# A change to a kernel

A Trainium2 kernel in raw Bass. Each change is traced through the code before it is run; then its result is given, and at the end why.

## The inputs

From the reference program:

~~~python
kernel_name = 'mk_cond_resid_d4_seqx_r4_27de65'
~~~

The reference program's inputs, by name, type and shape:

~~~text
x: float32 [8, 256, 1024]
condB_codebook: float32 [8]
itok_B_0_7: int32 [8]
itok_B_0_23: int32 [8]
itok_B_0_15: int32 [8]
L0_cond_weight: float32 [1024, 1024]
L0_cond_scale_log: float32 [1024, 8, 1]
L0_cond_lora_A: float32 [64, 1024]
L0_cond_lora_B: float32 [1024, 64]
L1_cond_W: float32 [1024, 1024]
L1_cond_Wr: float32 [8, 1024]
L1_cond_A: float32 [8, 16, 1024]
L1_cond_B: float32 [8, 1024, 16]
L2_cond_W: float32 [1024, 1024]
L2_cond_b: float32 [1024]
L2_cond_lora_As: float32 [32, 1024, 16]
L2_cond_lora_Bs: float32 [32, 16, 1024]
L3_cond_weight: float32 [16, 1024, 1024]
~~~

## The kernel

This version passes the check below. Parts that the changes do not touch are left out, as marked.

~~~python
from contextlib import ExitStack
import concourse.bass as bass
from concourse import mybir
F32 = mybir.dt.float32
F32R = mybir.dt.float32r
I32 = mybir.dt.int32
ALU = mybir.AluOpType
ACT = mybir.ActivationFunctionType
AX_X = mybir.AxisListType.X
P = 128
D = 1024
KT = D // P
NB = 8
# ... lines 14 to 17 left out
R1 = 16
ER = NE * R1
R0 = 64
R2 = 16
NL = 8
U0 = D
A0 = U0 + NB * R2
EC = A0 + ER + NE
EW = EC + R2
TW = ER + NE + R2
SLOT = [7 if i == 1 else 3 + i // 2 if i % 2 else i // 2 for i in range(NB)]
TILE_AT = [A0, A0 - R2]
A_AT, WR_AT, NOW_AT = [0, R2], [ER, R2 + ER], [ER + NE, 0]
LEFT = [(0, 384), (384, 512), (896, 256)]
RIGHT = [(0, 384), (384, 512), (896, 392)]
assert sum(LEFT[2]) == A0 and sum(RIGHT[2]) == EC
# ... lines 34 to 40 stand in the diff
ROUNDS = LEVELS + 5
CHUNKS = ([(0, m, c) for c in range(3) for m in range(2)] + [(0, m, c) for m in range(2, KT) for c in range(3)]
          + [(1, m, c) for m in range(KT) for c in ((2, 0, 1) if m == KT - 1 else (0, 1, 2))])
N1 = 3 * KT
TILE_DONE = [max(n for n, (s, m, _) in enumerate(CHUNKS) if (s, m) == divmod(i, KT)) + 1 for i in range(2 * KT)]
# ... lines 46 to 55 stand in the diff
    beats = iter([("beat", p, r) for p in range(PAIRS) for r in range(ROUNDS)])
    def some(n):
# ... lines 58 to 70 stand in the diff
        plan += [("w1", m + 1) if m + 1 < KT else ("w0", 0)]
        done = [("f", n) for n in range(3 * m - 3, 3 * m)]
        for n, beat in enumerate(some(ROUNDS_IN[m])):
            plan += done[n:n + 1] + [beat]
        plan += done[ROUNDS_IN[m]:]
    for c in range(3):
        plan += [("e1", c, kk) for kk in range(3)] + [("f", chunk_number(0, KT - 1, c)), ("e1", c, 3)]
    plan += [("w0", 1)] + some(ROUNDS_IN[KT])
    for m in range(1, KT):
        if m + 1 < KT:
            plan += [("w0", m + 1)]
        plan += [("f", N1 + 3 * m - 3 + i) for i in range(3)] + some(ROUNDS_IN.get(KT + m, 0))
        if m == 4:
            plan += [("lbias",)]
        if m == 6:
            plan += [("x", i) for i in range(4)]
    for c in (2, 0, 1):
        plan += [("e2", c, kk) for kk in range(3)] + [("f", chunk_number(1, KT - 1, c)), ("e2", c, 3)]
        plan += [("banks", chunk_number(1, KT - 1, c))]
    return plan
def build(nc, x, cb, lang, id2, id3, w0, scale_log, lora_a, lora_bt, w1, wrt, at, bcat,
          w2t, b, las, lbs, w3t, y):
    plan = phase1_plan()
    with ExitStack() as ctx:
        def sb(name, shape, dt):
            return ctx.enter_context(nc.sbuf_tensor(name, shape, dt))
        def sem(name):
            return ctx.enter_context(nc.semaphore(name))
        with ExitStack() as whole:
            def place(name, shape):
                return whole.enter_context(nc.sbuf_tensor(name, shape, F32))
            e_lo_w = place("e_both_w", [P, 2, KT, EW])[:, 1, :, :]
            mid_w = place("e_mid_w", [P, KT * EC + R2 * 2])
            w0_w = place("w0_w", [P, KT, D])
            ring_lo_w = place("ring_lo_w", [P, 4, 512])
            xraw = place("xraw", [P, 2, D])
        e_both = sb("e_both", [P, 2, KT, EW], F32R)
        mid = sb("e_mid", [P, KT * EC + R2 * 2], F32R)
        x_both = sb("x_both", [P, KT, D], F32R)
        ring_lo = sb("ring_lo", [P, 4, 512], F32R)
        x_pair = sb("x_pair", [P, 2, D], F32R)
        ring_hi = sb("ring_hi", [P, 4, 512], F32R)
        raw = sb("raw", [P, RAW, D], F32)
        tmp = sb("tmp", [P, 4, 512], F32)
        bc_hi = sb("bc_hi", [P, D], F32R)
        bc_lo = sb("bc_lo", [P, D], F32R)
# ... lines 117 to 120 left out
        ident = sb("ident", [P, P], F32)
# ... lines 122 to 126 left out
        thr = sb("thr", [P, NL], F32)
# ... lines 128 to 133 left out
        ids_sb = sb("ids_sb", [1, 2, NB], I32)
# ... lines 135 to 138 left out
        ps = ctx.enter_context(nc.psum_tensor("ps", [P, 8, 512], F32))
# ... lines 140 to 150 left out
        h2_tok = scales[:, :, :, :].rearrange("p a k e -> p (a k e)").rearrange("p (t c) -> p t c", t=4)
        gt_hi, gt_lo = bc_hi[:, 0:TG], bc_lo[:, 0:TG]
        bs_half = [bc_hi[0:96, TG:D], bc_lo[0:96, TG:D]]
        stack_b, stack_a, stack_al = bc_hi, bc_lo, x_pair[:, 1, :]
        acc = [tmp[:, 2 * i:2 * i + 2, :].rearrange("p a c -> p (a c)") for i in range(2)]
        def ring(of, i):
            return of[:, 2 * (i % 2):2 * (i % 2) + 2, :].rearrange("p a (c t) -> p (a c) t", t=P)
        def delta_of(p):
            return raw[:, 2 * (p % 2):2 * (p % 2) + 2, :].rearrange("p a (c t) -> p (a c) t", t=2 * P)
        bcat_up = e_mid[:, 7, 0:D].rearrange("p (k t) -> p k t", t=P)
        bcat_down = e_mid[:, 6, 0:D].rearrange("p (k t) -> p k t", t=P)
        bcat_raw = e_mid_w[:, 6, 0:D].rearrange("p (k t) -> p k t", t=P)
        def w1_raw(m):
            return w0_w[:, 6 + m % 2, :].rearrange("p (k t) -> p k t", t=P)
        def w0_raw(m):
            return w0_w[:, m, :].rearrange("p (k t) -> p k t", t=P)
# ... lines 167 to 174 stand in the diff
        s_w2 = [sem(f"s_w2_{i}") for i in range(9)]
        s_as = sem("s_as")
        s_a = sem("s_a")
        s_w1 = [sem(f"s_w1_{i}") for i in range(2)]
        s_w0 = [sem(f"s_w0_{m}") for m in range(KT)]
        s_w1_first = sem("s_w1_first")
        first_up = sem("first_up")
# ... lines 182 to 189 stand in the diff
        bcat_hi = sem("bcat_hi")
        bcat_lo = sem("bcat_lo")
        w2_diag = sem("w2_diag")
        w2_hi = sem("w2_hi")
        w2_lo = sem("w2_lo")
        as_hi = sem("as_hi")
        as_lo = sem("as_lo")
        a_hi = sem("a_hi")
        a_lo = sem("a_lo")
        ring_diag = sem("ring_diag")
        ring_up = sem("ring_up")
        ring_down = sem("ring_down")
        br_mm = sem("br_mm")
        br_up = sem("br_up")
        br_down = sem("br_down")
# ... lines 205 to 215 left out
        s_ident = sem("s_ident")
# ... lines 217 to 236 left out
        gt_done = sem("gt_done")
        part_done = sem("part_done")
        tok_done = sem("tok_done")
        h2_clear = sem("h2_clear")
        h2_tok_done = sem("h2_tok_done")
        h2t_mm = sem("h2t_mm")
        h2_hi_done = sem("h2_hi_done")
        h2_done = sem("h2_done")
        x3_mm = sem("x3_mm")
        x3_hi_done = sem("x3_hi_done")
        x3_done = sem("x3_done")
        y_mm = sem("y_mm")
        y_free = sem("y_free")
        y_even = sem("y_even")
        y_odd = sem("y_odd")
# ... lines 252 to 257 stand in the diff
        def w2_piece(c, kk):
            c0, w = LEFT[c]
            return slice(2 * kk, KT if c == 2 else 2 * kk + 2), slice(c0, min(c0 + w, D))
        def w2_diagonals(c, kk):
            return [k for k in range(KT) if CHUNK_OF[k] == c and (c == 2 or k // 2 == kk) and k != DVE_DIAG]
        def w2_diag_count(c, kk):
            order = [(i, j) for i in range(3) for j in W2_ORDER[i]]
            return sum(len(w2_diagonals(*piece)) for piece in order[:order.index((c, kk)) + 1])
        def step_of(p, r, i):
            return 2 * (ROUNDS * p + r) + i + 1
        def add_of(p, level, i):
            return 2 * ((LEVELS - 1) * p + level - 1) + i + 1
        def load_w2(queue, c, kk):
            ks, cols = w2_piece(c, kk)
# ... lines 272 to 277 stand in the diff
                if m >= 2:
                    sp.wait_ge(ring_down, m - 1)
                sp.dma_start(w1_raw(m), w1[:, m * P:(m + 1) * P].rearrange("(k p) c -> p k c", p=P)
                             ).then_inc(s_w1[m % 2], 16)
# ... lines 282 to 287 stand in the diff
            for kk in W2_ORDER[0][2:]:
                load_w2(sp, 0, kk)
            sp.dma_start(bcat_raw, bcat.rearrange("p (k t) -> p k t", t=P)).then_inc(s_bcat, 16)
# ... lines 291 to 303 stand in the diff
            for i in range(NB):
                a = sp.value_load(ids_sb[0:1, 0, i:i + 1], min_val=0, max_val=las.shape[0] - 1)
                sp.dma_start(as_raw[:, SLOT[i] * P:(SLOT[i] + 1) * P],
                             las[bass.ds(a, 1)].rearrange("a p c -> p (a c)")).then_inc(s_as, 16)
            load_w1(2)
            sp.dma_start(a_raw, at.rearrange("p (k t) -> p k t", t=P)).then_inc(s_a, 16)
            load_w0(2)
            load_w0(3)
            sp.dma_start(wr_raw[:, :, :], wrt).then_inc(s_a, 16)
            sp.dma_start(lang_i[:, :], lang.rearrange("(o n) -> o n", o=1).to_broadcast([P, NB])
                         ).then_inc(s_small, 16)
            sp.dma_start(bias_col[:, :], b).then_inc(s_small, 16)
            for m in range(3, KT):
                load_w1(m)
                if m == 3:
                    sp.wait_ge(as_lo, 1)
                    load_w0(4)
                if m == 4:
                    sp.wait_ge(a_lo, 2)
                    load_w0(5)
            for m in (6, 7):
                sp.wait_ge(ring_down, m + 1)
                load_w0(m)
            def load_x(g, i):
                sp.wait_ge(x_lo_done, 4 * g + i + 1)
                sp.dma_start(xraw[:, i % 2, :], x[bass.ds(g, 1), :, i * D:(i + 1) * D]
                             .rearrange("g p c -> p (g c)")).then_inc(s_x[i % 2], 16)
            def load_w3(g, j, k):
                slot = k % RAW
                a = sp.value_load(ids_sb[0:1, 1, bass.ds(2 * g + j, 1)], min_val=0,
                                  max_val=w3t.shape[0] - 1)
                sp.wait_ge(w3_lo, 2 * (16 * g + 8 * j + k + 1))
                sp.dma_start(raw[:, slot, :], w3t[bass.ds(a, 1), k * P:(k + 1) * P, :]
                             .rearrange("a p c -> p (a c)")).then_inc(s_w3[slot], 16)
            def load_bs(g):
                for j in range(2):
                    a = sp.value_load(ids_sb[0:1, 0, bass.ds(2 * g + j, 1)], min_val=0,
                                      max_val=lbs.shape[0] - 1)
                    sp.wait_ge(bs_done, 2 * (g + 1))
                    for c in range(3):
                        sp.dma_start(bs_raw[32 * c + R2 * j:32 * c + R2 * (j + 1), :],
# ... lines 345 to 357 left out
                        load_x(g + 1, 2 + k // 2)
            for i in range(4):
                load_x(0, i)
            with sp.Fori(0, G - 1) as g:
                group(g, False)
            group(G - 1, True)
            for i in (1, 3):
                h, t = divmod(i, 2)
                sp.wait_ge(y_odd, h + 1)
                sp.dma_start(y[4 * G - 2 + t:4 * G - 1 + t, :, h * 512:(h + 1) * 512]
                             .rearrange("t p c -> p (t c)"), tmp[:, i, :]).then_inc(y_out[i], 16)
        @block.gpsimd
        def _(pool):
            pool.memset(ident[:, :], 0.0).then_inc(s_ident, 1)
            pool.iota(iota_i[:, :], pattern=[[1, NE]], base=0, channel_multiplier=0).then_inc(s_iota, 1)
# ... lines 373 to 378 stand in the diff
            def add_identity(d):
                return pool.tensor_tensor(d, d, ident[:, :], ALU.add)
            for item in plan:
                if item[0] == "w2":
                    _, c, kk = item
                    for k in w2_diagonals(c, kk):
                        pool.wait_ge(s_w2[4 * c + kk], 16)
                        add_identity(e_lo_w[:, k, k * P:(k + 1) * P]).then_inc(w2_diag, 1)
                elif item[0] == "w1" and item[1] > 0:
# ... lines 388 to 397 stand in the diff
                    add_identity(w0_raw(m)[:, m, :]).then_inc(ring_diag, 1)
            def now(g, first):
                pool.wait_ge(h2t_mm, g)
                for j in range(2):
                    if j == 0:
                        cols, to = bass.ds(U0 + R2 * g, R2), EC
                    else:
                        cols, to = slice(A0 - R2, A0) if first else bass.ds(U0 + 3 * R2 + R2 * g, R2), A0 - R2
                    if j == 1 and first:
                        pool.sem_inc(now_ready, 1)
                    else:
                        pool.tensor_copy(e_both[:, :, :, to:to + R2], e_both[:, :, :, cols]).then_inc(now_ready, 1)
                    own = slice(R2 * j, R2 * (j + 1))
                    pool.tensor_copy(br_now_hi[:, j, own], br_hi[:, cols]).then_inc(now_ready, 1)
                    pool.tensor_copy(br_now_lo[:, j, own], br_lo[:, cols]).then_inc(now_ready, 1)
            def w3_identity(g, j, k):
                slot = k % RAW
                d = raw[:, slot, k * P:(k + 1) * P]
                pool.wait_ge(s_w3[slot], 16 * (4 * g + 2 * j + k // RAW + 1))
                pool.tensor_tensor(d, d, ident[:, :], ALU.add).then_inc(w3_diag, 1)
            def group(g, last):
                for j in range(2):
                    for k in range(KT):
                        w3_identity(g, j, k)
                        if j == 0 and k == 5 and not last:
                            now(g + 1, False)
            pool.wait_ge(br_down, 3)
            pool.wait_ge(e2_down, 4)
            now(0, True)
            pool.wait_ge(q_dve, step_of(PAIRS - 1, ROUNDS - 1, 1))
            pool.memset(h2_tok[:, :, :], 0.0).then_inc(h2_clear, 1)
            with pool.Fori(0, G - 1) as g:
                group(g, False)
# ... lines 431 to 446 stand in the diff
                act.wait_ge(s_w2[4 * c + kk], 16)
                if w2_diagonals(c, kk):
                    act.wait_ge(w2_diag, w2_diag_count(c, kk))
                if (c, kk) == (0, DVE_DIAG // 2):
                    act.wait_ge(w2_diag_dve, 1)
                act.activation(e_hi[:, ks, cols], e_lo_w[:, ks, cols], ACT.Copy).then_inc(w2_hi, 1)
            def split_ring(i, whole):
                if i == 0:
                    act.wait_ge(first_diag, 1)
                else:
                    act.wait_ge(ring_diag, i)
                if i >= 2:
                    act.wait_ge(chunk_mm, TILE_DONE[i - 2])
                ks = slice(0, KT if i else 4)
                act.activation(ring(ring_hi, i)[:, ks, :], whole[:, ks, :], ACT.Copy).then_inc(ring_up, 1)
# ... lines 462 to 467 left out
                                       bias=dif[:, LEVELS - 1 - level:LEVELS - level]).then_inc(q_add, 1)
            def evac(n):
                step, m, c = CHUNKS[n]
                c0, w = (LEFT, RIGHT)[step][c]
                act.wait_ge(chunk_mm, n + 1)
                act.activation((e_mid_w, e_lo_w)[step][:, m, c0:c0 + w], ps[:, CHUNK_BANK[n], 0:w],
                               ACT.Copy).then_inc(chunk_out, 1)
            def split_x(g, i):
                act.wait_ge(s_x[i % 2], 16 * (2 * g + i // 2 + 1))
                act.activation(x_hi[:, 2 * i:2 * i + 2, :], xraw[:, i % 2, :].rearrange("p (c t) -> p c t", c=2),
                               ACT.Copy).then_inc(x_hi_done, 1)
            for item in plan:
                what = item[0]
                if what == "delta":
                    delta(item[1])
# ... lines 483 to 493 stand in the diff
                    split_ring(item[1], w1_raw(item[1]))
                elif what == "w0":
                    split_ring(KT + item[1], w0_raw(item[1]))
                elif what == "br":
                    c0, w = LEFT[item[1]]
                    act.wait_ge(br_mm, item[1] + 1)
                    act.activation(br_hi[:, c0:c0 + w], ps[:, BR_BANK[item[1]], 0:w], ACT.Copy).then_inc(br_up, 1)
                elif what == "thr":
                    act.wait_ge(s_scale, 32)
                    act.activation(scl[:, :, :], scl[:, :, :], ACT.Exp).then_inc(s_exp, 1)
                elif what == "as":
                    act.wait_ge(s_as, 16 * NB)
                    act.activation(e_hi[:, :, U0:A0].rearrange("p k (b r) -> p k b r", b=NB),
                                   as_raw.rearrange("p (b k r) -> p k b r", b=NB, k=KT), ACT.Copy).then_inc(as_hi, 1)
                elif what == "a":
                    act.wait_ge(s_a, 32)
                    act.activation(e_hi[:, :, A0:A0 + ER], a_raw, ACT.Copy).then_inc(a_hi, 1)
                    act.activation(e_hi[:, :, A0 + ER:EC], wr_raw[:, :, :], ACT.Copy).then_inc(a_hi, 1)
                elif what == "beat":
                    if item[1:] == (0, 3):
                        act.wait_ge(s_set, SET_END)
                    beat(*item[1:])
                elif what == "f":
                    evac(item[1])
                elif what == "e1":
                    _, c, kk = item
                    c0, w = RIGHT[c]
                    ks, cols = slice(2 * kk, 2 * kk + 2), slice(c0, min(c0 + w, A0))
                    act.wait_ge(chunk_mm, chunk_number(0, KT - 1, c) + 1)
                    act.wait_ge(chunk_out, chunk_number(0, KT - 1, c) + 1 if kk == 3 else TILE_DONE[KT - 2])
                    act.activation(e_hi[:, ks, cols], e_mid_w[:, ks, cols], ACT.Copy).then_inc(e1_up, 1)
                elif what == "e2":
                    _, c, kk = item
                    c0, w = RIGHT[c]
                    ks, cols = slice(2 * kk, 2 * kk + 2), slice(c0, c0 + w)
                    act.wait_ge(chunk_mm, chunk_number(1, KT - 1, c) + 1)
                    act.wait_ge(chunk_out, chunk_number(1, KT - 1, c) + 1 if kk == 3 else TILE_DONE[2 * KT - 2])
                    act.activation(e_hi[:, ks, cols], e_lo_w[:, ks, cols], ACT.Copy).then_inc(e2_up, 1)
                elif what == "x":
                    act.wait_ge(ring_down, 2 * KT)
                    split_x(0, item[1])
                elif what == "banks":
                    act.wait_ge(chunk_out, item[1] + 1)
                    act.sem_inc(y_free, {0: 5, 1: 1, 2: 2}[CHUNK_BANK[item[1]]])
                    if CHUNK_BANK[item[1]] == 2:
                        act.sem_inc(y_mm, 4)
            def split_w3(g, j, k):
                act.wait_ge(w3_diag, 16 * g + 8 * j + k + 1)
                for h in range(2):
# ... lines 543 to 550 left out
                    act.activation(ring_hi[:, (2 * k + h) % 4, :], raw[:, k % RAW, h * 512:(h + 1) * 512],
                                   ACT.Copy).then_inc(w3_hi, 1)
            def y_evac(g, j, i):
# ... lines 554 to 557 left out
                act.activation(tmp[:, i, :], ps[:, Y_BANKS[j][2 * t + h], :], ACT.Copy).then_inc(y_free, 1)
# ... lines 559 to 561 left out
            def y_last(i):
# ... lines 563 to 565 left out
                act.activation(tmp[:, i, :], ps[:, Y_BANKS[1][2 * t + h], :], ACT.Copy).then_inc(y_even, 1)
# ... lines 567 to 569 left out
            def group(g, last):
# ... lines 571 to 573 left out
                act.activation(tok, ps[:, 4:8, TW:2 * TW], ACT.Copy).then_inc(part_done, 1)
                act.wait_ge(tok_done, g + 1)
                act.wait_ge(h2_clear, 1)
                for j in range(2):
                    act.activation(h2_tok[:, 2 * j:2 * j + 2, R2 * j:R2 * (j + 1)],
                                   tok[:, 2 * j:2 * j + 2, NOW_AT[j]:NOW_AT[j] + R2], ACT.Copy).then_inc(h2_tok_done, 1)
# ... lines 580 to 582 left out
                for h in range(2):
                    act.activation(bs_half[h], bs_raw[:, h * 512:(h + 1) * 512], ACT.Copy).then_inc(bs_hi1, 1)
                act.wait_ge(gt_mm, g + 1)
                act.activation(gt_hi, ps[:, 7, :], ACT.Copy).then_inc(gt_hi_done, 1)
                act.wait_ge(h2t_mm, g + 1)
                act.activation(h2_k[0:32, :], ps[0:32, 5, :], ACT.Copy, scale=2.0).then_inc(h2_hi_done, 1)
                act.activation(h2_k[32:64, :], ps[0:32, 5, :], ACT.Copy, scale=2.0).then_inc(h2_hi_done, 1)
                for m in range(KT):
                    act.wait_ge(x3_mm, KT * g + m + 1)
                    act.activation(x3_hi[:, m, :], ps[:, m % 5, :], ACT.Identity,
# ... lines 593 to 619 left out
        def _(dve):
# ... lines 621 to 625 left out
            def minus(out, whole, hi):
                return dve.tensor_tensor(out, whole, hi.bitcast(F32), ALU.subtract)
            def thresholds():
# ... lines 629 to 639 left out
                def s(i):
                    return thr[:, i:i + 1]
# ... lines 642 to 659 left out
                dve.wait_ge(s_bias, 2)
                dve.tensor_tensor(lbias[:, :, :], iota_f[:, :].unsqueeze(1).to_broadcast([P, NB, NE]),
                                  lang_f[:, :].unsqueeze(2).to_broadcast([P, NB, NE]), ALU.is_equal).then_inc(s_bias, 1)
                dve.wait_ge(s_bias, 3)
                dve.tensor_scalar(lbias[:, :, :], lbias[:, :, :], 5.0, None, ALU.mult).then_inc(s_bias, 1)
            def split_ring(i, whole):
                dve.wait_ge(ring_up, i + 1)
                ks = slice(0, KT if i else 4)
                minus(ring(ring_lo, i)[:, ks, :], whole[:, ks, :], ring(ring_hi, i)[:, ks, :]).then_inc(ring_down, 1)
            def beat(p, r):
                level = r - 2
                for i in range(2):
                    m = 2 * p + i
                    q = w0_raw(m)
                    qf = w0_w[:, m, :]
                    dl = delta_of(p)[:, :, i * P:(i + 1) * P]
# ... lines 676 to 682 stand in the diff
                    else:
                        dve.wait_ge(q_dve, step_of(p, r - 1, i))
                    if r == 1:
                        ins = dve.tensor_tensor(q, q, rscl[:, :, m:m + 1].to_broadcast([P, KT, P]), ALU.mult)
                    elif level == 0:
                        ins = dve.tensor_scalar(acc[i], qf, thr[:, k:k + 1], dif[:, k:k + 1], ALU.is_gt, ALU.mult)
                    elif 1 <= level < LEVELS:
                        ins = dve.scalar_tensor_tensor(out=acc[i], in0=qf, scalar=thr[:, k:k + 1], in1=acc[i],
                                                       op0=ALU.is_gt, op1=ALU.mult)
                    elif r == ROUNDS - 3:
                        ins = dve.scalar_tensor_tensor(out=acc[i], in0=acc[i], scalar=cbt[:, 1, 0:1], in1=qf,
                                                       op0=ALU.add, op1=ALU.subtract)
                    elif r == ROUNDS - 2:
                        ins = dve.tensor_tensor(acc[i], acc[i], qf, ALU.add)
                    elif r == ROUNDS - 1:
                        for kt in range(KT):
# ... lines 699 to 702 left out
            def split_x(g, i):
                dve.wait_ge(x_hi_done, 4 * g + i + 1)
                minus(x_lo[:, 2 * i:2 * i + 2, :], xraw[:, i % 2, :].rearrange("p (c t) -> p c t", c=2),
                      x_hi[:, 2 * i:2 * i + 2, :]).then_inc(x_lo_done, 1)
            n_w2 = n_e1 = n_e2 = 0
            for item in plan:
                what = item[0]
                if what == "w1_first":
                    dve.wait_ge(s_w1_first, 16)
                    dve.tensor_copy(ring(ring_hi, 0)[:, 4:KT, :], w1_raw(0)[:, 4:KT, :]).then_inc(first_up, 1)
                    dve.wait_ge(first_up, 1)
                    minus(ring(ring_lo, 0)[:, 4:KT, :], w1_raw(0)[:, 4:KT, :], ring(ring_hi, 0)[:, 4:KT, :]
                          ).then_inc(first_down, 1)
                elif what == "w1_diag":
                    dve.wait_ge(s_w1[0], 16)
                    dve.wait_ge(s_ident, 4)
                    dve.tensor_tensor(w1_raw(0)[:, 0, :], w1_raw(0)[:, 0, :], ident[:, :], ALU.add
                                      ).then_inc(first_diag, 1)
                elif what == "w2_diag":
                    dve.wait_ge(s_w2[DVE_DIAG // 2], 16)
                    d = e_lo_w[:, DVE_DIAG, DVE_DIAG * P:(DVE_DIAG + 1) * P]
                    dve.tensor_tensor(d, d, ident[:, :], ALU.add).then_inc(w2_diag_dve, 1)
# ... lines 725 to 735 stand in the diff
                    dve.wait_ge(w2_hi, n_w2)
                    minus(e_lo[:, ks, cols], e_lo_w[:, ks, cols], e_hi[:, ks, cols]).then_inc(w2_lo, 1)
                elif what == "w1":
                    split_ring(item[1], w1_raw(item[1]))
                elif what == "w0":
                    split_ring(KT + item[1], w0_raw(item[1]))
                elif what == "br":
                    c0, w = LEFT[item[1]]
                    dve.wait_ge(br_up, item[1] + 1)
                    minus(br_lo[:, c0:c0 + w], ps[:, BR_BANK[item[1]], 0:w], br_hi[:, c0:c0 + w]).then_inc(br_down, 1)
                elif what == "thr":
                    thresholds()
                elif what == "lbias":
                    language_bias()
                elif what == "as":
                    dve.wait_ge(as_hi, 1)
                    minus(e_lo[:, :, U0:A0].rearrange("p k (b r) -> p k b r", b=NB),
                          as_raw.rearrange("p (b k r) -> p k b r", b=NB, k=KT),
                          e_hi[:, :, U0:A0].rearrange("p k (b r) -> p k b r", b=NB)).then_inc(as_lo, 1)
                elif what == "a":
                    dve.wait_ge(a_hi, 2)
                    minus(e_mid[:, :, A0:A0 + ER], a_raw, e_hi[:, :, A0:A0 + ER]).then_inc(a_lo, 1)
                    minus(e_mid[:, :, A0 + ER:EC], wr_raw[:, :, :], e_hi[:, :, A0 + ER:EC]).then_inc(a_lo, 1)
                elif what == "beat":
                    beat(*item[1:])
                    if item[1:] == (PAIRS - 1, 0):
                        dve.sem_inc(x_lo_done, X_CREDIT)
                    if item[1:] == (PAIRS - 1, ROUNDS - 1):
                        dve.wait_ge(q_dve, step_of(PAIRS - 1, ROUNDS - 1, 1))
                        dve.sem_inc(w3_lo, W3_CREDIT)
                elif what == "e1":
                    _, c, kk = item
                    c0, w = RIGHT[c]
                    n_e1 += 1
                    ks, cols = slice(2 * kk, 2 * kk + 2), slice(c0, min(c0 + w, A0))
                    dve.wait_ge(e1_up, n_e1)
                    minus(e_mid[:, ks, cols], e_mid_w[:, ks, cols], e_hi[:, ks, cols]).then_inc(e1_down, 1)
                elif what == "e2":
                    _, c, kk = item
                    c0, w = RIGHT[c]
                    n_e2 += 1
                    ks, cols = slice(2 * kk, 2 * kk + 2), slice(c0, c0 + w)
                    dve.wait_ge(e2_up, n_e2)
                    minus(e_lo[:, ks, cols], e_lo_w[:, ks, cols], e_hi[:, ks, cols]).then_inc(e2_down, 1)
                elif what == "x":
                    split_x(0, item[1])
            dve.wait_ge(chunk_out, 2 * N1)
            dve.sem_inc(bs_done, BS_CREDIT)
            def split_w3(g, j, k):
                for h in range(2):
# ... lines 786 to 788 left out
                    minus(ring_lo[:, s4, :], raw[:, k % RAW, h * 512:(h + 1) * 512],
                          ring_hi[:, s4, :]).then_inc(w3_lo, 1)
            def gating(g):
# ... lines 792 to 797 left out
                dve.tensor_tensor(tok, ps[:, 4:8, 0:TW], tok, ALU.add).then_inc(tok_done, 1)
# ... lines 799 to 834 left out
            def group(g, last):
# ... lines 836 to 838 left out
                for h in range(2):
                    dve.wait_ge(bs_hi1, 2 * g + h + 1)
                    v = bs_half[h][32:64, :]
                    minus(v, bs_raw[32:64, h * 512:(h + 1) * 512], v).then_inc(bs_done, 1)
                dve.wait_ge(gt_hi_done, g + 1)
                minus(gt_lo, ps[:, 7, :], gt_hi).then_inc(gt_done, 1)
                dve.wait_ge(h2_hi_done, 2 * (g + 1))
                dve.scalar_tensor_tensor(out=h2_k[64:96, :], in0=ps[0:32, 5, :], scalar=2.0,
                                         in1=h2_k[0:32, :].bitcast(F32), op0=ALU.mult, op1=ALU.subtract
                                         ).then_inc(h2_done, 1)
                for m in range(KT):
                    dve.wait_ge(x3_hi_done, KT * g + m + 1)
                    dve.scalar_tensor_tensor(out=x3_lo[:, m, :], in0=ps[:, m % 5, :], scalar=bias_col[:, m:m + 1],
# ... lines 852 to 859 left out
                    if k in (5, 6) and not last:
                        split_x(g + 1, k - 3)
                if last:
                    for i in (1, 3):
                        dve.wait_ge(y_mm, 4 + 8 * G - 4 + i + 1)
                        dve.wait_ge(y_out[i], Y_CREDIT + 16 * (2 * G - 1))
                        dve.tensor_copy(tmp[:, i, :], ps[:, Y_BANKS[1][2 * (i % 2) + i // 2], :]).then_inc(y_odd, 1)
            with dve.Fori(0, G - 1) as g:
                group(g, False)
            group(G - 1, True)
        @block.tensor
        def _(pe):
            def product(out, a, b_, start, stop, **kw):
                pe.matmul(out, a[0], b_[0], start=start, stop=False, **kw)
                pe.matmul(out, a[0], b_[1], start=False, stop=False, **kw)
# ... lines 875 to 886 stand in the diff
                                    skip_group_check=True)
                ins.then_inc(delta_mm, 1)
            def wait_left(c, k):
                if c == 2 and k == 0:
                    pe.wait_ge(w2_lo, 9)
                    pe.wait_ge(as_lo, 1)
                elif c < 2 and k % 2 == 0:
                    pe.wait_ge(w2_lo, 4 * c + W2_ORDER[c].index(k // 2) + 1)
            def br(c):
# ... lines 896 to 901 stand in the diff
                    ins = product(ps[:, BR_BANK[c], 0:w], (bcat_up[:, k, :], bcat_down[:, k, :]),
                                  (e_hi[:, k, c0:c0 + w], e_lo[:, k, c0:c0 + w]), k == 0, k == KT - 1)
                ins.then_inc(br_mm, 1)
            def chunk(n):
                step, m, c = CHUNKS[n]
                c0, w = (LEFT, RIGHT)[step][c]
# ... lines 908 to 913 stand in the diff
                    pe.wait_ge(chunk_out, {4: 1, 5: 2, 6: 3, 8: 4, 9: 5}.get(n, n - 5))
                if n == N1:
                    pe.wait_ge(a_lo, 2)
                ks = [2 * kk + i for kk in (W2_ORDER[0] if n == 0 else range(4)) for i in range(2)]
                for k in ks:
                    if (step, m) == (0, 0):
                        wait_left(c, k)
                    if n == 0 and k in (0, 2):
                        pe.wait_ge(ring_down, 1)
                    if n == 0 and k == 4:
                        pe.wait_ge(first_down, 1)
                    if n >= N1 and m == 0 and k % 2 == 0:
                        pe.wait_ge(e1_down, 4 * c + k // 2 + 1)
                    ins = product(ps[:, CHUNK_BANK[n], 0:w], (ring(ring_hi, i)[:, k, :], ring(ring_lo, i)[:, k, :]),
                                  (e_hi[:, k, c0:c0 + w], (e_lo, e_mid)[step][:, k, c0:c0 + w]),
                                  k == ks[0], k == ks[-1])
# ... lines 930 to 956 stand in the diff
                pe.wait_ge(y_free, KT * g + 8)
                for k in range(KT):
                    for t in range(4):
                        cols, ecols = slice(t * P, (t + 1) * P), slice(TILE_AT[t // 2], TILE_AT[t // 2] + TW)
                        pe.matmul(ps[:, 4 + t, 0:2 * TW].rearrange("p (h c) -> p h c", h=2), x_hi[:, k, cols],
                                  e_both[:, :, k, ecols], start=k == 0, stop=False, skip_group_check=True)
                        ins = pe.matmul(ps[:, 4 + t, 0:TW], x_lo[:, k, cols], e_hi[:, k, ecols],
                                        start=False, stop=k == KT - 1, skip_group_check=True)
                ins.then_inc(t_done, 1)
            def x3_main(g, m):
                if m < 3:
                    pe.wait_ge(y_free, KT * g + 5 + m)
                if m == 3:
                    pe.wait_ge(e2_down, 12)
                if m >= 5:
                    pe.wait_ge(x3_done, KT * g + m - 4)
                for k in range(KT):
# ... lines 974 to 976 left out
                    cols = slice(m * P, (m + 1) * P)
                    ins = product(ps[:, m % 5, :], (e_hi[:, k, cols], e_lo[:, k, cols]),
# ... lines 979 to 981 left out
            def x3_gate(g, m):
                cols = slice(m * P, (m + 1) * P)
                product(ps[:, m % 5, :], (br_hi[:, cols], br_lo[:, cols]), (gt_hi, gt_lo), False, False,
                        skip_group_check=True)
            def x3_close(g, m):
                ins = pe.matmul(ps[:, m % 5, :], bs_half[m // 4][:, (m % 4) * P:(m % 4 + 1) * P], h2_k[:, :],
                                start=False, stop=True, skip_group_check=True)
                ins.then_inc(x3_mm, 1)
            def turn_h2(g):
                pe.wait_ge(h2_tok_done, 2 * (g + 1))
                for t in range(4):
                    pe.matmul(ps[0:32, 5, t * P:(t + 1) * P], h2_tok[:, t, :], ident[:, :],
                              start=t == 0, stop=False, is_transpose=True, skip_group_check=True)
            def turn_g(g):
                pe.wait_ge(g_done, 4 * (g + 1))
                for t in range(4):
                    at = A_AT[t // 2]
                    ins = pe.transpose(ps[:, 7, t * P:(t + 1) * P], tok[:, t, at:at + ER], ident[:, :])
                ins.then_inc(gt_mm, 1)
            def h2_add(g):
                pe.wait_ge(gt_done, g + 1)
                for j in range(2):
                    cols = slice(2 * j * P, 2 * (j + 1) * P)
                    ins = product(ps[0:32, 5, cols], (br_now_hi[:, j, :], br_now_lo[:, j, :]),
                                  (gt_hi[:, cols], gt_lo[:, cols]), False, True, skip_group_check=True)
                ins.then_inc(h2t_mm, 1)
            def y_product(g, j):
                banks = Y_BANKS[j]
                for k in range(KT):
                    if j == 0:
                        pe.wait_ge(x3_done, KT * g + max(k + 1, 5))
                    for h in range(2):
                        pe.wait_ge(w3_lo, W3_CREDIT + 32 * g + 16 * j + 2 * k + h + 1)
                        s4 = (2 * k + h) % 4
                        for t in range(2):
                            cols = slice((2 * j + t) * P, (2 * j + t + 1) * P)
                            ins = product(ps[:, banks[2 * t + h], :], (x3_hi[:, k, cols], x3_lo[:, k, cols]),
# ... lines 1019 to 1053 left out
def kernel(**inputs):
# ... lines 1055 to 1059 left out
    arrays = {
# ... lines 1061 to 1067 left out
        "lora_a": a["L0_cond_lora_A"],
        "lora_b_t": a["L0_cond_lora_B"].T,
        "w1": a["L1_cond_W"],
# ... lines 1071 to 1083 left out
    y = nc.dram_tensor("y", (NB * TB // P, P, D), mb.dt.float32, kind="ExternalOutput").ap()
    build(nc, *aps, y)
    r = run_bass_kernel_spmd(nc, [arrays], core_ids=[0])
    return r.results[0]["y"].reshape(NB, TB, D)
~~~

## The check

Each version is built for the chip and then run in the instruction-level simulator with its race detector on. The run must end, and the outputs must be finite and agree with the reference within bounds. A version can fail by a data race, a semaphore race, a deadlock, NaN or inf, wrong values, a read of memory that it has not written, or a refusal by the build. The simulator fills memory that was never written with NaN and refuses most reads of bytes that still belong to an earlier tile.

## Change 1, to the kernel above

~~~diff
--- before.py
+++ after.py
@@ -34,7 +34,7 @@
 CHUNK_OF = [0, 0, 0, 1, 1, 1, 1, 2]
 W2_ORDER = [(2, 3, 1, 0), (0, 1, 2, 3), (0,)]
 RAW = 4
-WARM_UP = (9, 2, 3, 2)
+WARM_UP = 8
 DVE_DIAG = 1
 LEVELS = NL - 1
 PAIRS = KT // 2
@@ -46,10 +46,15 @@
 BR_AFTER = {0: 0, 2: 1, 4: 2}
 BR_BANK = [1, 4, 1]
 CHUNK_BANK = [0, 2, 3, 5, 0, 2] + [(n + 3) % 6 for n in range(6, 2 * N1)]
-LORA_AFTER = {3: 4, 4: 5, 5: 6, 6: 7, 8: 8, 9: 9, 11: 10, 12: 11, 15: 12, 16: 13, 18: 14, 19: 15}
+LORA_EARLY = [0, 1, 4, 5, 2, 3, 6, 7]
+LORA_AFTER = {8: 8, 9: 9, 11: 10, 12: 11, 15: 12, 16: 13, 18: 14, 19: 15}
 ROUNDS_FIRST = 8
 ROUNDS_IN = {2: 5, 3: 4, 4: 5, 5: 4, 6: 4, 7: 0, 8: 2, 9: 5, 10: 5, 11: 5, 12: 1}
 assert ROUNDS_FIRST + sum(ROUNDS_IN.values()) == PAIRS * ROUNDS
+def lora_number(u):
+    return LORA_EARLY.index(u) if u in LORA_EARLY else u
+def lora_bank(u):
+    return LORA_EARLY.index(u) if u in LORA_EARLY else 6 + u % 2
 def chunk_number(step, m, c):
     return CHUNKS.index((step, m, c))
 def phase1_plan():
@@ -58,13 +63,15 @@
         return [next(beats) for _ in range(n)]
     def deltas(*units):
         return [("delta", u) for u in units]
-    plan = [("w1_first",), ("w2", 0, W2_ORDER[0][0]), ("w1_diag",), ("w2", 0, W2_ORDER[0][1]), ("w1", 0), ("w2_diag",)]
-    plan += [("w2", 0, kk) for kk in W2_ORDER[0][2:]] + [("bcat",), ("w1", 1), ("f", 0)]
-    plan += [("w2", 1, 0), ("w2", 1, 1), ("br", 0), ("w2", 1, 2), ("w2", 1, 3), ("lora",), ("f", 1), ("thr",)]
-    plan += [("f", 2)] + deltas(0, 1, 2, 3) + [("w2", 2, 0)] + some(2) + [("as",), ("br", 1)] + some(2) + [("f", 3)]
-    plan += deltas(4) + some(1) + [("w1", 2), ("f", 4)] + some(1) + deltas(5) + some(1) + [("br", 2)]
-    plan += some(1) + [("f", 5)]
-    plan += deltas(6) + [("w1", 3)] + some(1) + deltas(7) + some(1) + [("a",)] + some(ROUNDS_IN[2] - 2)
+    early = iter(deltas(*LORA_EARLY))
+    plan = [("lora_first",), next(early), ("w1_first",), ("w2", 0, W2_ORDER[0][0]), ("w1_diag",)]
+    plan += [("w2", 0, W2_ORDER[0][1]), ("w1", 0), ("w2_diag",)]
+    plan += [("w2", 0, kk) for kk in W2_ORDER[0][2:]] + [("bcat",), next(early), next(early), ("w1", 1), ("f", 0)]
+    plan += [("w2", 1, 0), next(early), ("w2", 1, 1), ("br", 0), next(early), ("w2", 1, 2), ("w2", 1, 3)]
+    plan += [("thr",), ("lora",), ("f", 1)] + list(early) + [("w2", 2, 0), ("as",)] + some(2) + [("f", 2)]
+    plan += some(2) + [("br", 1)] + some(1) + [("f", 3)] + some(1) + [("w1", 2), ("f", 4)] + some(2) + [("br", 2)]
+    plan += some(0) + [("f", 5)]
+    plan += [("w1", 3)] + some(2) + [("a",)] + some(ROUNDS_IN[2] - 2)
     late = {3: (8, 9), 4: (10, 11), 6: (12, 13), 7: (14, 15)}
     for m in range(3, KT):
         plan += deltas(*late.get(m, ()))
@@ -167,8 +174,8 @@
         as_raw = w0_w[:, 4, :]
         a_raw = w0_w[:, 5, :].rearrange("p (k t) -> p k t", t=P)
         s_ids = sem("s_ids")
-        s_lora_b = sem("s_lora_b")
-        s_lora_a = sem("s_lora_a")
+        s_lora_b = [sem(f"s_lora_b{h}") for h in range(2)]
+        s_lora_a = [sem(f"s_lora_a{h}") for h in range(2)]
         s_scale = sem("s_scale")
         s_small = sem("s_small")
         s_bcat = sem("s_bcat")
@@ -182,8 +189,11 @@
         first_diag = sem("first_diag")
         w2_diag_dve = sem("w2_diag_dve")
         first_down = sem("first_down")
-        lora_hi = sem("lora_hi")
-        lora_lo = sem("lora_lo")
+        lora_a_hi = sem("lora_a_hi")
+        lora_a_low = sem("lora_a_low")
+        lora_a_lo = sem("lora_a_lo")
+        lora_b_hi = sem("lora_b_hi")
+        lora_b_lo = sem("lora_b_lo")
         lora_clear = sem("lora_clear")
         delta_mm = sem("delta_mm")
         delta_out = sem("delta_out")
@@ -252,6 +262,7 @@
         y_out = [sem(f"y_out{i}") for i in range(4)]
         block = ctx.enter_context(nc.Block())
         SET_END, BIAS_END = 19, 4
+        HALF = [slice(0, 512), slice(512, D)]
         Y_BANKS = [[3, 4, 5, 6], [0, 2, 1, 7]]
         X_CREDIT, W3_CREDIT, BS_CREDIT, Y_CREDIT = 2, 2 * RAW, 2, 16
         GATE_STEPS, GATE_DV = 21, 14
@@ -272,6 +283,8 @@
             queue.dma_start(e_lo_w[:, ks, cols],
                          w2t[ks.start * P:ks.stop * P, cols].rearrange("(k p) c -> p k c", p=P)
                          ).then_inc(s_w2[4 * c + kk], 16)
+        def load_lora_a(queue, h):
+            queue.dma_start(xraw[0:R0, 1, HALF[h]], lora_a[:, HALF[h]]).then_inc(s_lora_a[h], 16)
         @block.sync
         def _(sp):
             def load_w1(m):
@@ -282,6 +295,7 @@
             def load_w0(m):
                 sp.dma_start(w0_raw(m), w0[:, m * P:(m + 1) * P].rearrange("(k p) c -> p k c", p=P)
                              ).then_inc(s_w0[m], 16)
+            load_lora_a(sp, 0)
             sp.dma_start(w1_raw(0)[:, 4:KT, :], w1[512:D, 0:P].rearrange("(k p) c -> p k c", p=P)).then_inc(s_w1_first, 16)
             load_w2(sp, 0, W2_ORDER[0][1])
             sp.dma_start(w1_raw(0)[:, 0:4, :], w1[0:512, 0:P].rearrange("(k p) c -> p k c", p=P)).then_inc(s_w1[0], 16)
@@ -291,13 +305,13 @@
             load_w1(1)
             for kk in range(4):
                 load_w2(sp, 1, kk)
-            sp.dma_start(xraw[0:R0, 0, :], lora_bt).then_inc(s_lora_b, 16)
-            for half in (slice(0, R0), slice(R0, P)):
-                sp.dma_start(xraw[half, 1, :], lora_a).then_inc(s_lora_a, 16)
+            load_lora_a(sp, 1)
             sp.dma_start(scl[:, :, :], scale_log).then_inc(s_scale, 16)
             sp.dma_start(cbt[:, 0, :], cb.rearrange("(o n) -> o n", o=1).to_broadcast([P, NL])
                          ).then_inc(s_scale, 16)
             load_w2(sp, 2, 0)
+            sp.dma_start(ids_sb[0:1, 0, :], id2.rearrange("(o n) -> o n", o=1)).then_inc(s_ids, 16)
+            sp.dma_start(ids_sb[0:1, 1, :], id3.rearrange("(o n) -> o n", o=1)).then_inc(s_ids, 16)
             load_w0(0)
             load_w0(1)
             sp.wait_ge(s_ids, 32)
@@ -373,6 +387,7 @@
             pool.wait_ge(s_ident, 1)
             pool.affine_select(out=ident[:, :], in_=ident[:, :], compare_op=ALU.not_equal, fill=1.0, base=0,
                                pattern=[[-1, P]], channel_multiplier=1).then_inc(s_ident, 1)
+            pool.memset(stack_al[R0:P, :].bitcast(F32), 0.0).then_inc(lora_clear, 1)
             pool.memset(br_now_hi[:, :, :].bitcast(F32), 0.0).then_inc(s_ident, 1)
             pool.memset(br_now_lo[:, :, :].bitcast(F32), 0.0).then_inc(s_ident, 1)
             pool.wait_ge(s_ident, 4)
@@ -388,10 +403,6 @@
                     m = item[1]
                     pool.wait_ge(s_w1[m % 2], 16 * (m // 2 + 1))
                     add_identity(w1_raw(m)[:, m, :]).then_inc(ring_diag, 1)
-                elif item[0] == "lora":
-                    pool.wait_ge(lora_hi, 2)
-                    pool.memset(stack_al[R0:P, :].bitcast(F32), 0.0).then_inc(lora_clear, 1)
-                    pool.wait_ge(lora_clear, 1)
                 elif item[0] == "w0":
                     m = item[1]
                     pool.wait_ge(q_dve, step_of(m // 2, ROUNDS - 1, m % 2))
@@ -431,16 +442,16 @@
             group(G - 1, True)
         @block.scalar
         def _(act):
+            for h in range(2):
+                act.dma_start(xraw[0:R0, 0, HALF[h]], lora_bt[:, HALF[h]]).then_inc(s_lora_b[h], 16)
             load_w2(act, 0, W2_ORDER[0][0])
-            act.dma_start(ids_sb[0:1, 0, :], id2.rearrange("(o n) -> o n", o=1)).then_inc(s_ids, 16)
-            act.dma_start(ids_sb[0:1, 1, :], id3.rearrange("(o n) -> o n", o=1)).then_inc(s_ids, 16)
             def delta(u):
                 p, q = divmod(u, 4)
-                act.wait_ge(delta_mm, u + 1)
+                act.wait_ge(delta_mm, lora_number(u) + 1)
                 if p >= 2:
                     act.wait_ge(q_dve, step_of(p - 2, ROUNDS - 1, 1))
                 act.activation(delta_of(p)[:, 2 * q:2 * q + 2, :],
-                               ps[:, 6 + u % 2, :].rearrange("p (k t) -> p k t", t=2 * P), ACT.Copy,
+                               ps[:, lora_bank(u), :].rearrange("p (k t) -> p k t", t=2 * P), ACT.Copy,
                                scale=0.5).then_inc(delta_out, 1)
             def split_w2(c, kk):
                 ks, cols = w2_piece(c, kk)
@@ -483,11 +494,17 @@
                 elif what == "bcat":
                     act.wait_ge(s_bcat, 16)
                     act.activation(bcat_up, bcat_raw, ACT.Copy).then_inc(bcat_hi, 1)
+                elif what == "lora_first":
+                    act.wait_ge(s_lora_b[0], 16)
+                    act.activation(stack_b[0:R0, HALF[0]], xraw[0:R0, 0, HALF[0]], ACT.Copy).then_inc(lora_b_hi, 1)
+                    act.wait_ge(s_lora_a[0], 16)
+                    act.activation(stack_a[R0:P, HALF[0]], xraw[0:R0, 1, HALF[0]], ACT.Copy).then_inc(lora_a_low, 1)
+                    act.wait_ge(s_lora_b[1], 16)
+                    act.activation(stack_b[0:R0, HALF[1]], xraw[0:R0, 0, HALF[1]], ACT.Copy).then_inc(lora_b_hi, 1)
                 elif what == "lora":
-                    act.wait_ge(s_lora_b, 16)
-                    act.activation(stack_b[0:R0, :], xraw[0:R0, 0, :], ACT.Copy).then_inc(lora_hi, 1)
-                    act.wait_ge(s_lora_a, 32)
-                    act.activation(stack_a[:, :], xraw[:, 1, :], ACT.Copy).then_inc(lora_hi, 1)
+                    act.wait_ge(s_lora_a[1], 16)
+                    act.activation(stack_a[0:R0, HALF[1]], xraw[0:R0, 1, HALF[1]], ACT.Copy).then_inc(lora_a_hi, 1)
+                    act.activation(stack_a[R0:P, HALF[1]], xraw[0:R0, 1, HALF[1]], ACT.Copy).then_inc(lora_a_low, 1)
                 elif what == "w2":
                     split_w2(*item[1:])
                 elif what == "w1":
@@ -676,7 +693,7 @@
                     k = LEVELS - 1 - level
                     if r == 0:
                         dve.wait_ge(s_w0[m], 16)
-                        dve.wait_ge(delta_out, 4 * (p + 1))
+                        dve.wait_ge(delta_out, max(4 * (p + 1), len(LORA_EARLY)))
                         ins = dve.tensor_tensor(q, q, dl, ALU.add)
                     elif 1 <= level < LEVELS:
                         dve.wait_ge(q_add, add_of(p, level, i))
@@ -725,11 +742,19 @@
                 elif what == "bcat":
                     dve.wait_ge(bcat_hi, 1)
                     minus(bcat_down, bcat_raw, bcat_up).then_inc(bcat_lo, 1)
+                elif what == "lora_first":
+                    dve.wait_ge(s_lora_a[0], 16)
+                    dve.tensor_copy(stack_a[0:R0, HALF[0]], xraw[0:R0, 1, HALF[0]]).then_inc(lora_a_hi, 1)
+                    dve.wait_ge(lora_a_hi, 1)
+                    dve.wait_ge(lora_a_low, 1)
+                    minus(stack_al[0:R0, HALF[0]], xraw[0:R0, 1, HALF[0]], stack_a[0:R0, HALF[0]]).then_inc(lora_a_lo, 1)
+                    for h in range(2):
+                        dve.wait_ge(lora_b_hi, h + 1)
+                        minus(stack_b[R0:P, HALF[h]], xraw[0:R0, 0, HALF[h]], stack_b[0:R0, HALF[h]]).then_inc(lora_b_lo, 1)
                 elif what == "lora":
-                    dve.wait_ge(lora_hi, 1)
-                    minus(stack_b[R0:P, :], xraw[0:R0, 0, :], stack_b[0:R0, :]).then_inc(lora_lo, 1)
-                    dve.wait_ge(lora_hi, 2)
-                    minus(stack_al[0:R0, :], xraw[0:R0, 1, :], stack_a[0:R0, :]).then_inc(lora_lo, 1)
+                    dve.wait_ge(lora_a_hi, 2)
+                    dve.wait_ge(lora_a_low, 2)
+                    minus(stack_al[0:R0, HALF[1]], xraw[0:R0, 1, HALF[1]], stack_a[0:R0, HALF[1]]).then_inc(lora_a_lo, 1)
                 elif what == "w2":
                     n_w2 += 1
                     ks, cols = w2_piece(*item[1:])
@@ -875,12 +900,12 @@
                 return pe.matmul(out, a[1], b_[0], start=False, stop=stop, **kw)
             def lora(u):
                 p, q = divmod(u, 4)
-                if u >= 2:
+                if u >= len(LORA_EARLY):
                     pe.wait_ge(delta_out, u - 1)
                 a_cols = slice(2 * P * p, 2 * P * (p + 1))
                 for i in range(2):
                     k = 2 * q + i
-                    out, b_cols = ps[:, 6 + u % 2, 2 * P * i:2 * P * (i + 1)], slice(k * P, (k + 1) * P)
+                    out, b_cols = ps[:, lora_bank(u), 2 * P * i:2 * P * (i + 1)], slice(k * P, (k + 1) * P)
                     pe.matmul(out, stack_b[:, b_cols], stack_a[:, a_cols], start=i == 0, stop=False,
                               skip_group_check=True)
                     ins = pe.matmul(out, stack_b[:, b_cols], stack_al[:, a_cols], start=False, stop=True,
@@ -896,6 +921,8 @@
                 c0, w = LEFT[c]
                 if c == 0:
                     pe.wait_ge(bcat_lo, 1)
+                if c < 2:
+                    pe.wait_ge(delta_out, BR_BANK[c] + 1)
                 if c == 2:
                     pe.wait_ge(br_down, 1)
                 for k in range(KT):
@@ -908,6 +935,8 @@
                 i = KT * step + m
                 if (step, m) != (0, 0):
                     pe.wait_ge(ring_down, i + 1)
+                if n < 4:
+                    pe.wait_ge(delta_out, CHUNK_BANK[n] + 1)
                 if n in (7, 10):
                     pe.wait_ge(br_down, 2 if n == 7 else 3)
                 elif n >= 4:
@@ -930,27 +959,24 @@
                     if n == 2 * N1 - 3 and k == 0:
                         ins.then_inc(ring_free, 2 * KT - 2)
                 ins.then_inc(chunk_mm, 1)
-            def warm_up(n):
-                for _ in range(n):
-                    pe.matmul(ps[:, 7, 0:P], ident[:, :], ident[:, :], start=True, stop=True)
             pe.wait_ge(s_ident, 4)
-            warm_up(WARM_UP[0])
-            pe.wait_ge(s_w1_first, 16)
-            warm_up(WARM_UP[1])
-            pe.wait_ge(s_w2[W2_ORDER[0][0]], 16)
-            warm_up(WARM_UP[2])
-            pe.wait_ge(w2_hi, 1)
-            warm_up(WARM_UP[3])
+            for _ in range(WARM_UP):
+                pe.matmul(ps[:, 7, 0:P], ident[:, :], ident[:, :], start=True, stop=True)
+            pe.wait_ge(lora_clear, 1)
+            pe.wait_ge(lora_a_low, 1)
+            pe.wait_ge(lora_a_lo, 1)
+            for n, u in enumerate(LORA_EARLY):
+                if n % 4 == 0:
+                    pe.wait_ge(lora_b_lo, n // 4 + 1)
+                lora(u)
             for n in range(2 * N1):
                 chunk(n)
-                if n == 2:
-                    pe.wait_ge(lora_lo, 2)
-                    pe.wait_ge(lora_clear, 1)
-                    for u in range(4):
-                        lora(u)
                 if n in BR_AFTER:
                     br(BR_AFTER[n])
                 if n in LORA_AFTER:
+                    if LORA_AFTER[n] == len(LORA_EARLY):
+                        pe.wait_ge(lora_a_lo, 2)
+                        pe.wait_ge(lora_a_low, 2)
                     lora(LORA_AFTER[n])
             def low_rank(g):
                 pe.wait_ge(now_ready, 6 * (g + 1))
~~~

### Trace

1. The hunks in order.
- `WARM_UP` becomes 8.
- `LORA_EARLY = [0,1,4,5,2,3,6,7]`; `lora_bank(u)` sends these to PSUM banks 0 to 7 in that order, later units to `6 + u % 2`; `lora_number` gives issue order.
- The plan gains `lora_first` and moves the eight early `delta` items forward; `thr` now precedes `lora`.
- `s_lora_b`, `s_lora_a` become pairs; `lora_a_hi`, `lora_a_low`, `lora_a_lo`, `lora_b_hi`, `lora_b_lo` replace `lora_hi`, `lora_lo`.
- `HALF`; `load_lora_a` fills `xraw[0:64, 1, HALF[h]]`.
- SP loads the A halves and the ids; ACT loads the B halves.
- Pool's memset of `stack_al[64:128]` moves to the start; its `lora` branch goes, with `wait_ge(lora_hi, 2)` and `wait_ge(lora_clear, 1)`.
- ACT `delta` uses the new number and bank; ACT and DVE gain `lora_first` and a new `lora`.
- DVE `beat` waits `delta_out >= max(4(p+1), 8)`.
- PE: new waits in `br`, `chunk` and before `lora` calls; early loras run before chunk 0.

2. Plan counts. Beats before the loop: 2+2+1+1+2+0 = 8 = `ROUNDS_FIRST`, then 2+3 = 5 = `ROUNDS_IN[2]`. The old plan gives 2+2+1+1+1+1 = 8 and 1+1+3 = 5, so the totals agree. Five `next(early)` calls yield 0, 1, 4, 5, 2; `list(early)` yields 3, 6, 7. ACT evacuates in PE's order, so `delta_out = j+1` means bank j is drained, and `lora_number(u)+1` matches `delta_mm`.

3. Early banks against their next writers. Chunks 0 to 3 use banks 0, 2, 3, 5 and wait `delta_out` 1, 3, 4, 6. `br(0)` (bank 1) waits 2, `br(1)` (bank 4) waits 5. `lora(8)` (bank 6) waits 7, `lora(9)` (bank 7) waits 8; `lora(10)` waits 9, the evacuation of unit 8; `lora(15)` waits 14, unit 13. Every bank is drained before reuse. Warm-up and unit 7 share bank 7; the Trainium skill, "PSUM — Partial Sum Buffer", states that matmuls complete in program order, and `start=i == 0` clears the bits.

4. Operand coverage. Early units have p = 0 or 1, so `a_cols` stay in 0:512 = `HALF[0]`. Units 0, 1, 4, 5 have k = 0 to 3 (B columns 0:512, `lora_b_lo >= 1`); units 2, 3, 6, 7 have k = 4 to 7 (`lora_b_lo >= 2` at n = 4). `lora_b_lo` follows `lora_b_hi` h+1; `lora_a_lo` follows `lora_a_hi`; `lora_a_low` and `lora_clear` are waited directly. Units 8 onward need `HALF[1]` of A and wait `lora_a_lo >= 2`, `lora_a_low >= 2`. All bytes read are written first.

5. Can different increments meet a wait? `lora_a_hi` is raised once by DVE (`lora_first`) and once by ACT (`lora`), and DVE waits for 1. ACT reaches `lora` only after its `br 0` item, which needs `br_mm >= 1`; PE gets there after `wait_ge(lora_a_lo, 1)`, which DVE raises after its wait for 1. ACT's increment is thus ordered behind that wait. The second increments of `lora_a_low` and `lora_a_lo` follow the same chain. `lora_b_lo` 1 and `lora_b_hi` 1 count one engine's two instructions. Each DMA half has its own semaphore; `s_ids` is waited at the full 32. No ambiguity appears.

6. Deadlock, first part. `lora_first` on ACT needs only DMAs; DVE needs those ACT copies; Pool reaches `s_ident` 4 and `lora_clear` unaided. PE then issues all eight loras without waiting on `delta_out`. Chunk 0 needs `delta_out` 1, `w2_lo` up to 4, `ring_down` 1, `first_down`; all precede `("f", 0)`. `br(0)` needs `bcat_lo` and `delta_out` 2; chunk 1 needs `delta_out` 3; both deltas precede `f 0`. Chunk 2 needs 4 (unit 5), placed before ACT's `br 0`, and `w1 1`. Chunk 1's `w2_lo` 7 and 8 come after ACT's `br 0`, which needs only `br(0)`, issued before chunk 1. No cycle so far.

7. Deadlock, second part. After `f 1` ACT drains units 3, 6, 7, giving `delta_out` 8, then `w2 2 0`, `as`. Beat (0,0) on DVE needs 8 and `s_w0[0]`, `s_w0[1]`, loaded before SP's first blocking `load_w1(2)` (`ring_down` 1). `br(1)` needs 5, chunk 3 needs 6. Chunk 4 waits `chunk_out` 1 and `wait_left(2, 0)`: `w2_lo` 9 and `as_lo`, both earlier than `f 4`. `("w1", 2)` waits `chunk_mm >= TILE_DONE[0]` = 5 (chunk 4 is (0,0,2)) while standing before `f 4`; chunk 4 needs only `br(1)` and chunk 3 ahead of it, whose waits are met. Chunk 5 waits `chunk_out` 2, `br(2)` waits `br_down` 1. `("w1", 3)` waits `chunk_mm` 6 after `f 5`. Delta 8 waits `q_dve` for pair 0's last round; 13 beats precede it and `PAIRS * ROUNDS` = 44 gives 11 rounds per pair. The chain ends.

8. Delta destinations. `delta_of(0)` is `raw[:, 0:2]`, `delta_of(1)` is `raw[:, 2:4]`; the interleaved order writes disjoint slices. Pair 0 needs units 0 to 3, the last being increment 6, covered by 8. Pairs 2 and 3 wait 12 and 16.

9. The moved memset. `stack_al` is `x_pair[:, 1, :]`, placed over `xraw[:, 1]`. The old code loaded A into partitions 64:128, hence `wait_ge(lora_hi, 2)`. No DMA writes those partitions now and ACT reads `xraw[0:R0, 1]`, so that wait guards nothing. The dropped `wait_ge(lora_clear, 1)` ordered the memset for Pool; the later `x` load into `xraw[:, 1]` follows `x_lo_done`, credited at beat (3,0) after `delta_out` 16, which descends from PE's `lora_clear` wait. The neighbouring memsets touch `br_now_*` only.

10. In-place `minus` on `stack_al[0:64]` overwrites `xraw[0:64, 1]`, which ACT reads. Half 0: DVE waits `lora_a_low >= 1` and its own copy. Half 1: it waits `lora_a_hi` 2 and `lora_a_low` 2. Both readers finish first.

11. Legality and values. `act.activation(stack_a[R0:P], xraw[0:R0])` shifts 64 partitions, quadrant-aligned; `h2_k[32:64]` from `ps[0:32]` is a printed ACT shift of that kind, though from PSUM. The DVE `minus` inputs both start at partition 0. DVE's copy into F32R has the form of `w1_first`. The sum is Bhi·Ahi + Blo·Ahi + Bhi·Alo as before; should DVE and ACT round differently, the upper A copy differs only in the term multiplied by Blo, which is negligible.

12. Moved items. `stack_b`, `stack_a` are `bc_hi`, `bc_lo`, with no printed earlier user. `thr` on DVE now precedes `lora` and `f 1`; `scl`, `cbt` load before any SP wait. The bodies of `thresholds()` and ACT's `beat` are partly left out. Removed warm-up waits guarded nothing that `wait_left` and `first_down` do not cover.

13. Weighing. No race, cycle or unwritten read was found in the printed lines. The riskiest new access is the in-place `minus` over `xraw[0:64, 1]` against ACT's shifted copy, closed by `dve.wait_ge(lora_a_low, 1)` and `dve.wait_ge(lora_a_low, 2)`; next is the two-engine `lora_a_hi`, closed by the chain in step 5. The version is expected to pass.

Verdict before the run: it passes the check (chance of passing: 82 in 100).

### Result

The version failed with a data race.

~~~text
RaceCondition: Serialization hazard (Pool instruction with Q7 core 4 writing SBUF partitions 64-79 then Pool instruction with Q7 core 0 writing SBUF partitions 64-79): the earlier instruction is Pool instruction #8 and engine Pool is only synchronized with Pool instructions through #5 when the current instruction issues; two Q7 cores both reading, or both writing, the same 16 SBUF partitions at the same time can corrupt data and hang the Pool engine (seen on trn2 hardware). Make the Pool engine wait for the earlier instruction's completion before it issues the current one.
Earlier instruction:
I-967 :  PL TensorScalarAffineSelect out=[dt.float32@ident_set:[[128, 128], [1, 128]]] in=[R[Pool_val_1065353216_968], dt.float32@ident_set:[[128, 128], [1, 128]]] base=0 pattern=[[-1, 128]] channel_multiplier=1 compare_op=AluOpType.not_equal fill_value=nan  update:S[s_ident]++1
Current instruction:
I-970 :  PL Memset out=[dt.float32@x_pair_set+132096:[[2048, 64], [1, 1024]]] mode=Const constant=0  update:S[lora_clear]++1
~~~

## Trying a fix

Pool #8 is the `affine_select` on `ident`, starting at partition 0, so core 4 writes partitions 64-79. The current `Memset` is the moved `stack_al[R0:P, :]` line: its operand starts at 64, so core 0 writes 64-79. The only preceding Pool wait, `s_ident` 1, covers `ident`'s memset, hence #5, not #8. Program order does not hold the cores together. Step 9 checked the bytes, not the cores. Formerly `wait_ge(lora_hi, 2)` stood before this memset and `wait_ge(lora_clear, 1)` after it; the change removed both. The same slip follows: `br_now_hi`'s memset, likely over 128 partitions, and otherwise `add_identity`, would follow a core-0 write unwaited. A repair needs a wait on each side. Below `wait_ge(s_ident, 4)` the first already stands, leaving one wait to add.

~~~diff
--- before.py
+++ after.py
@@ -388,8 +388,9 @@
             pool.affine_select(out=ident[:, :], in_=ident[:, :], compare_op=ALU.not_equal, fill=1.0, base=0,
                                pattern=[[-1, P]], channel_multiplier=1).then_inc(s_ident, 1)
-            pool.memset(stack_al[R0:P, :].bitcast(F32), 0.0).then_inc(lora_clear, 1)
             pool.memset(br_now_hi[:, :, :].bitcast(F32), 0.0).then_inc(s_ident, 1)
             pool.memset(br_now_lo[:, :, :].bitcast(F32), 0.0).then_inc(s_ident, 1)
             pool.wait_ge(s_ident, 4)
+            pool.memset(stack_al[R0:P, :].bitcast(F32), 0.0).then_inc(lora_clear, 1)
+            pool.wait_ge(lora_clear, 1)
             def add_identity(d):
                 return pool.tensor_tensor(d, d, ident[:, :], ALU.add)
~~~

`s_ident` 4 counts `ident`'s memset, the `affine_select` and both `br_now_*` memsets, so all are complete before the shifted memset issues; `lora_clear` 1 completes it before the first `add_identity`. Neither wait depends on another engine, so no cycle arises, and PE's wait for `lora_clear` still ends. Semaphore totals stay the same. The remaining risk is a fault hidden behind this early stop, in the new `lora_first` chain or the reordered evacuations, partly resting on left-out lines. Chance of passing: 83 in 100.

The patched version passed the check.

The run confirms that completion waits on both sides of the `stack_al` memset suffice in the check; the patched version was not run on a chip. The patch cures the fault and keeps the rest of the change: it only moves the memset and adds one wait. The cause guessed at `br_now_hi`'s shape. Its "otherwise `add_identity`" holds only for a move without the added wait: in the failing version `wait_ge(s_ident, 4)` already stood between.

## Why change 1 failed

Two Q7 cores must not both write, or both read, the same 16 SBUF partitions at once, even in different tensors. The message states the rule as seen on trn2; the Trainium skill, "GPSIMD Engine Reference", agrees that consecutive Pool instructions are no barrier between cores. Before the change, `wait_ge(s_ident, 4)` and `wait_ge(lora_hi, 2)` came first; ACT raised `lora_hi` after its `w2_diag` and `ring_diag` waits, which covered Pool's earlier adds.

The trace in hindsight. Step 9 went wrong at "so that wait guards nothing"; "The neighbouring memsets touch `br_now_*` only." is true but does not decide the question. The step assumed that Pool instructions on different tensors cannot conflict, and never looked at the preceding `affine_select`. The trailing `pool.wait_ge(lora_clear, 1)`, Pool waiting on itself, was the printed sign of a Pool-to-Pool constraint. The step explained it away through the later `x` load.

Step 7 miscounts: `LEVELS` = 7, `ROUNDS` = 12, `PAIRS * ROUNDS` = 48, not 11 and 44; 13 beats still cover pair 0. Step 6 swaps two chunks: chunk 1 is (0,1,0) and needs `w1 1`; chunk 2 is (0,0,1) and needs `w2_lo` 5 to 8. Neither slip creates a cycle, and the patched version ran to the end. Step 13 repeats the miss of step 9: it ranks the in-place `minus` and `lora_a_hi` as the risks and leaves the moved memset out.

To carry over. When a Pool compute instruction is moved among others whose operands start at another partition, so that different Q7 cores both write, or both read, the same 16 partitions, check that Pool waits for the earlier one's completion, both before and after the moved instruction, even where the tensors differ. A removed wait of Pool on its own semaphore needs its purpose found before it is called idle.
